# Transformer block followed by a second context-attention layer and RMS normalisation

A Trainium2 kernel in raw Bass, and a series of changes to it. Each change is traced through the code, then its result is given.

The kernel normalises 2048 tokens, runs self-attention and cross-attention with sixteen heads in groups of four, then a feed-forward part and a second attention layer over the context. The tensor engine computes projections, scores and weighted values in PSUM, the scalar engine copies and exponentiates, the vector engine takes maxima, remainders and norms, and gpsimd sets constants, adds biases and loads the context keys. Query and key projections are split into a high part and a remainder, staged in a ring of four slots, stored to DRAM, and loaded back per group as stacked rows for two 64-row tiles. Each engine has its own instruction stream, and counted semaphores such as `pool_step`, `rest_done`, `part_out`, `k_in` and `w_in["k2"]` order writers before readers.

## The inputs

The reference program's inputs, by name, type and shape:

~~~text
x: float32 [2, 1024, 256]
ctx_1024: float32 [2, 77, 256]
L0_xattn_Wq1: float32 [256, 256]
L0_xattn_Wkv1: float32 [256, 512]
L0_xattn_Wo1: float32 [256, 256]
L0_xattn_bo1: float32 [256]
L0_xattn_Wq2: float32 [256, 256]
L0_xattn_Wkv2: float32 [256, 512]
L0_xattn_Wo2: float32 [256, 256]
L0_xattn_bo2: float32 [256]
L0_xattn_Wff1: float32 [256, 2048]
L0_xattn_bff1: float32 [2048]
L0_xattn_Wff2: float32 [1024, 256]
L0_xattn_bff2: float32 [256]
L0_xattn_ln1_s: float32 [256]
L0_xattn_ln1_b: float32 [256]
L0_xattn_ln2_s: float32 [256]
L0_xattn_ln2_b: float32 [256]
L0_xattn_ln3_s: float32 [256]
L0_xattn_ln3_b: float32 [256]
L1_xattn_Wq: float32 [256, 256]
L1_xattn_bq: float32 [256]
L1_xattn_Wk: float32 [256, 256]
L1_xattn_bk: float32 [256]
L1_xattn_Wv: float32 [256, 256]
L1_xattn_bv: float32 [256]
L1_xattn_Wfc: float32 [256, 256]
L1_xattn_bfc: float32 [256]
L1_xattn_norm_w: float32 [256]
~~~

## The kernel

This version passes the check below. Parts that the changes do not touch are left out, as marked.

~~~python
from contextlib import ExitStack
import numpy as np
import concourse.bass as bass
from concourse import mybir
F32 = mybir.dt.float32
F32R = mybir.dt.float32r
I32 = mybir.dt.int32
ACT = mybir.ActivationFunctionType
ALU = mybir.AluOpType
AX = mybir.AxisListType
P = 128
B, S, D = 2, 1024, 256
T = B * S
NC = D // P
TILES = T // P
BLK = 512
BLOCKS = T // BLK
TPB = BLK // P
H, DH = 16, 16
HG = 4
GROUPS = B * H // HG
GPB = GROUPS // B
KC = S // P
CTX = 77
CTXP = 96
CTXE = CTX + 1
F = 4 * D
FC = F // P
TILE_ROWS, HT = 64, 2
HP = HG // HT
PARTS = 2
RING = 4
HID_RING = 4
FF_LAG = 3
ROWS = 3 * DH
MROW = ROWS
KROWS = ROWS + PARTS
SCALE = 64 ** -0.5
L1_SCALE = 1.0 / 16.0
LN_EPS = 1e-5
RMS_EPS = 1e-8
Q_RUNS = ((0, 2), (2, 1))
K_RUNS = ((0, 1), (1, 2))
RUNS = HT * len(Q_RUNS)
HEADS = (0, 2, 1, 3)
COL_LN = 0
COL_FF = 12
COL_BQ, COL_BK, COL_BV = 28, 30, 32
N_COLS = 34
ROW_BO1, ROW_BO2, ROW_BFF2, ROW_W, ROW_BFC = range(5)
def build(nc, a):
    with ExitStack() as ctx:
        ends, sizes = {}, {}
        def sb(name, shape, dt=F32):
            t = ctx.enter_context(nc.sbuf_tensor(name, shape, dt))
            ends[name] = nc.sbuf_base
            sizes[name] = int(np.prod(shape[1:])) * mybir.dt.size(dt)
            return t
        def over(name, old, shape, dt, start=0):
            return nc.alloc_sbuf_tensor_at(name, shape, dt, offset=ends[old] - sizes[old] + start)
        def sem(name):
            return ctx.enter_context(nc.semaphore(name))
        def scratch(name, shape, dt):
            return nc.dram_tensor(name, shape, dt).ap()
# ... lines 65 to 91 left out
        def ring(v):
            return v[:, 0:RING * PARTS * BLK].rearrange("p (s i n) -> p s i n", s=RING, i=PARTS)
# ... lines 94 to 120 left out
        ps = ctx.enter_context(nc.psum_tensor("ps", [P, 8, BLK], F32))
        ST, PV, MISC = 4, 6, 7
        CHAIN = 2
# ... lines 124 to 153 left out
        IDENTS_SET, V_PADS_SET, STACK_SET, CONSTS = 2, 4, 8, 15
        block = ctx.enter_context(nc.Block())
        LN1, ATT1, LN2, ATT2, LN3, X3 = range(6)
        LAST_PAIR = GROUPS // 2 - 1
        def num(g):
            return 2 * g[0] + g[1]
        def after(g):
            return (g[0], 1) if g[1] == 0 else (g[0] + 1, 0)
        Q2_SLOT = (0, 2, 1, 3)
        def q2_slot(G, half):
            return qs[:, Q2_SLOT[G % 4], half, :, :]
        def rows_of(tile, n):
            return slice(TILE_ROWS * tile, TILE_ROWS * tile + n)
        def max_rows(tile):
            return slice(TILE_ROWS * tile + MROW, TILE_ROWS * tile + KROWS)
        TURNS = [(LN1, blk) for blk in range(BLOCKS)]
# ... lines 170 to 172 left out
        def turn_bank(phase, blk, c):
            if phase == LN1:
                return 2 * (blk % 2) + c
            return c if (phase, blk) == (ATT1, BLOCKS - 1) else CHAIN + c
        def out_bank(k):
            return CHAIN + k % 2 if k < 2 * TILES else WIDE[k % TPB]
        def proj_bank(u):
            return (4 if u < PROJ_2 else CHAIN) + u % 2
        def part(u):
            return (part_1 if u < PROJ_2 else part_2)[:, u % RING, :, 0:width(u)]
        CHAIN_1, CHAIN_2 = 17, 12
        TAIL = (1, 1, 1, 1, 1, 2, 1, 2, 1, 2, 2, 2)
        AHEAD, FIRST_S2 = 6, (0, 1, 0, 1, 0, 1, 0, 1) * 2
        UNITS = 8
        def pieces(G, n):
            if G == 0:
                return 1 if n in (1, 3, 5) else 0
            return 1 if G >= GROUPS - 3 and n % 2 == 0 else 0
        FF_PIECES = (1, 2, 2, 2, 2, 1, 1, 1)
        assert sum(TAIL) == CHAIN_1 == AHEAD + sum(FIRST_S2) + sum(pieces(0, n) for n in range(UNITS))
        assert sum(FF_PIECES) == CHAIN_2 == sum(pieces(G, n) for G in range(1, GROUPS) for n in range(UNITS))
        LINEAR, GATE, WIDE = 4, 5, (0, 1, 6, 7)
        def x3_step(n):
            blk, i = divmod(n - FF_LAG - FC, FC)
            return (blk, i) if 0 <= blk < BLOCKS - 1 and n < FC * BLOCKS + FF_LAG else (0, None)
        def chunk_used(eng, n):
            blk, f = divmod(n, FC)
            if f == FC - 1:
                eng.wait_ge(y_full, 2 * TILES + TPB * (blk + 1))
            else:
                eng.wait_ge(narrowed, (FC - 1) * blk + f + 1)
        def st_bank(g, k, h):
            tail = isinstance(g[0], int) and g == (LAST_PAIR, 1) and k >= LEAD
            return (ST, ST + 1, 0, 1)[h] if tail else ST + h % 2
        EARLY = 2
        LEAD = 4
        PROJ = [(k, o, blk) for blk in range(2) for k in "qk" for o in range(NC)]
# ... lines 210 to 215 left out
        FIRST_PAIR = 2
        SETUP_1, SETUP_2 = 6, 5
        def first_of(blk):
            return TPB * blk if blk < 2 else PROJ_K2 + TPB * (blk - 2)
        def width(u):
            return B * CTX if PROJ[u][0] == "k2" else BLK
        def advance(chain, n):
            for _ in range(n):
                next(chain)
        def parts_stored(eng, upto):
            for slot in range(RING):
                eng.wait_ge(part_out[slot], 16 * len(range(slot, upto, RING)))
        @block.sync
        def _(eng):
            def chunks(w):
                return w.rearrange("(c p) n -> p c n", p=P)
            x_v = a["x"].rearrange("b (t p) d -> p (b t) d", p=P)
            def load_x(blk):
                eng.dma_start(x[:, TPB * blk:TPB * blk + TPB, :], x_v[:, TPB * blk:TPB * blk + TPB, :]).then_inc(x_in[blk], 16)
            load_x(0)
            eng.dma_start(cols[:, :], a["cols"]).then_inc(w_in["cols"], 16)
            eng.dma_start(wq1[:, :, :], chunks(a["Wq1"])).then_inc(w_in["wqkv1"], 16)
            eng.dma_start(wkv1[:, :, :], chunks(a["Wkv1"])).then_inc(w_in["wqkv1"], 16)
            for blk in range(1, BLOCKS):
                load_x(blk)
            eng.dma_start(ctxT[:, :, :], chunks(a["ctxT"])).then_inc(w_in["ctx"], 16)
            eng.dma_start(wq2[:, :, :], chunks(a["Wq2"])).then_inc(w_in["w2"], 16)
            eng.dma_start(wkv2[:, :, :], chunks(a["Wkv2"])).then_inc(w_in["w2"], 16)
            for t, n in ((wql, "Wq"), (wkT, "WkT"), (wvT, "WvT"), (wfcT, "WfcT")):
                eng.dma_start(t[:, :, :], chunks(a[n])).then_inc(w_in["wl1"], 16)
            eng.dma_start(rows[:, :, :], a["rows"].partition_broadcast(P)).then_inc(w_in["rows"], 16)
            eng.dma_start(wo1[:, :, :], chunks(a["Wo1"])).then_inc(w_in["wo1"], 16)
            def store_parts(u):
                kind, o, blk = PROJ[u]
                eng.wait_ge(rest_done, u + 1)
                slot = u % RING
                if kind == "k2":
                    dst = k2_d[o]
                elif kind == "k":
                    dst = k_d[NC * (blk // 2) + o, :, :, BLK * (blk % 2):BLK * (blk % 2) + BLK]
                else:
                    dst = {"q": q_d, "q2": q2_d}[kind][blk % 2, NC * (blk // 2) + o]
                eng.dma_start(dst.rearrange("i r n -> r i n"), part(u)).then_inc(part_out[slot], 16)
            def store_v(t):
                eng.wait_ge(v_done, t + 2)
                b, kc, pair = t // KC, t % KC, t // 2 % 2
                eng.dma_start(v_d[:, kc:kc + 2, GPB * P * b:GPB * P * b + GPB * P],
                              vstage[:, 2 * pair:2 * pair + 2, :, :].rearrange("p t h d -> p t (h d)")).then_inc(v_out[pair], 16)
            def load_stack(dst, src, gg, runs, done):
                for tile in range(HT):
                    at = HG * gg + HP * tile
                    for i, n in runs:
                        rows = src[0:n].rearrange("i (r h) n -> (i r) h n", r=DH)[:, at:at + HP, :]
                        row = TILE_ROWS * tile + DH * i
                        eng.dma_start(dst[row:row + DH * n, :, :].bitcast(F32).rearrange("r h n -> r (h n)"),
                                      rows.rearrange("r h n -> r (h n)")).then_inc(done, 16)
            def load_group(g):
                pair, slot = g
                def of(d):
                    return d[bass.ds(pair, 1)].rearrange("o i p n -> (o i) p n")
                load_stack(stack[:, 2 + slot, :, :], of(k_d), slot, K_RUNS, k_in[slot])
                for h in range(2):
                    load_stack(qs[:, slot, h, :, :], of(q_d[h]), slot, Q_RUNS, q_in[h][slot])
            def load_v(g):
                G, slot = num(g), g[1]
                eng.dma_start(v1[:, slot, :, :], v_d[:, :, bass.ds(P * G, P)]).then_inc(v_in[slot], 16)
            def load_max(g, half):
                G, slot = num(g), g[1]
                eng.wait_ge(m_copied, 2 * G + half + 1)
                n = PARTS * HP * TPB
                for tile in range(HT):
                    eng.dma_start(qs[max_rows(tile), slot, half, :, :].bitcast(F32).rearrange("i h n -> i (h n)"),
                                  mT[n * tile:n * tile + n, half, :]).then_inc(m_in[half], 16)
            def v_stored(tiles):
                for s in range(2):
                    eng.wait_ge(v_out[s], 16 * tiles // 4)
            for blk in range(BLOCKS):
                if blk == 2:
                    parts_stored(eng, PROJ_B0)
                    eng.wait_ge(pool_step, STACK_SET)
                    load_group((0, 0))
                    v_stored(KC)
                    load_v((0, 0))
                    for u in range(PROJ_B0, PROJ_K2):
                        store_parts(u)
                for i in range(TPB):
                    store_parts(first_of(blk) + i)
                    if i % 2 == 1:
                        store_v(TPB * blk + i - 1)
                if blk == 2:
                    load_group((0, 1))
                    load_v((0, 1))
            parts_stored(eng, PROJ_2)
            v_stored(TILES)
            load_max((0, 0), 0)
            eng.dma_start(wo2[:, :, :], chunks(a["Wo2"])).then_inc(w_in["wo2"], 16)
            eng.dma_start(wff1[:, :, :], chunks(a["Wff1"])).then_inc(w_in["wff"], 16)
            eng.dma_start(wff2[:, :, :], chunks(a["Wff2"])).then_inc(w_in["wff"], 16)
            def self_group(g, loads):
                n = after(g)
# ... lines 316 to 329 left out
            def load_q2(G, halves=(0, 1)):
                for h in halves:
                    load_stack(q2_slot(G, h), q2_d[h, G // 2], G % 2, Q_RUNS, q2_in[h][G % 4])
            def load_max_2(G):
                eng.wait_ge(m_copied, 2 * GROUPS + G + 1)
                n = PARTS * HP * KC
                for tile in range(HT):
                    eng.dma_start(stack[max_rows(tile), Q2_SLOT[G % 4], :, :].bitcast(F32).rearrange("i h n -> i (h n)"),
                                  mT[n * tile:n * tile + n, G % 2, :]).then_inc(m2_in[G % 4], 16)
            half = PROJ_2 + 2 * NC
            for u in range(PROJ_2, half):
# ... lines 341 to 357 left out
                if G + 2 < GROUPS:
                    load_max_2(G + 2)
                if G + 4 < GROUPS:
                    load_q2(G + 4, (1,))
            out_v = a["out"].rearrange("b (t p) d -> p (b t) d", p=P)
            for blk in range(BLOCKS):
                if blk < BLOCKS - 1:
                    eng.wait_ge(l_out, TPB * (blk + 1))
                else:
                    eng.wait_ge(l_last, TPB)
                eng.dma_start(out_v[:, TPB * blk:TPB * blk + TPB, :], x[:, TPB * blk:TPB * blk + TPB, :]).then_inc(y_out, 16)
            eng.wait_ge(y_out, 16 * BLOCKS)
        @block.gpsimd
        def _(eng):
            done = [0]
            def alone(ins):
                done[0] += 1
                ins.then_inc(pool_step, 1)
                eng.wait_ge(pool_step, done[0])
            alone(eng.memset(ident[:, :], 0.0))
            alone(eng.affine_select(out=ident[:, :], in_=ident[:, :], compare_op=ALU.not_equal, fill=1.0, base=0,
                                    pattern=[[-1, P]], channel_multiplier=1))
            alone(eng.memset(vstage[:, :, :, :], 0.0))
            alone(eng.memset(vstage[:, :, :, DH:DH + 1], 1.0))
            alone(eng.memset(ones[:, :], 1.0))
            alone(eng.memset(mpart[:, :, :], 0.0))
            upper = [slice(TILE_ROWS * tile + 32, TILE_ROWS * tile + 64) for tile in range(HT)]
            for half in upper:
                alone(eng.memset(stack[half, 2:4, :, :].bitcast(F32), 1.0))
            alone(eng.memset(k2[:, :, :, :, :].bitcast(F32), 0.0))
            for half in upper:
                alone(eng.memset(k2[half, :, :, :, 0:CTX].bitcast(F32), 1.0))
            alone(eng.memset(v2[:, :, :, :], 0.0))
            alone(eng.memset(v2[0:CTX, :, :, :].rearrange("p b g (h d) -> p (b g) h d", h=HG)[:, :, :, DH:DH + 1], 1.0))
            alone(eng.memset(vw[:, :, :], 0.0))
            alone(eng.memset(p1T[:, :, :], 0.0))
            assert done[0] == CONSTS
            eng.wait_ge(w_in["rows"], 16)
            for n, row in enumerate((ROW_BO1, ROW_BO2, ROW_BFF2)):
                for blk in range(BLOCKS):
                    eng.wait_ge(tok_ready, TPB * (BLOCKS * n + blk + 1))
                    xb = x[:, TPB * blk:TPB * blk + TPB, :]
                    eng.tensor_tensor(xb, xb, rows[:, row:row + 1, :].to_broadcast([P, TPB, D]), ALU.add).then_inc(bias_added, 1)
                if n == 1:
                    eng.wait_ge(w_in["wff"], 32)
                    eng.wait_ge(pv_done, 16 * GROUPS)
                    for f in range(0, FC, 2):
                        hi, w = wff2_hi[:, f:f + 2, :], wff2[:, f:f + 2, :]
                        eng.tensor_copy(hi, w).then_inc(w2_split, 1)
                        eng.wait_ge(w2_split, f + 1)
                        eng.tensor_tensor(wff2_lo[:, f:f + 2, :], w, hi.bitcast(F32), ALU.subtract).then_inc(w2_split, 1)
                        eng.wait_ge(w2_split, f + 2)
                if n == 0:
                    parts_stored(eng, PROJ_K2)
                    for b in range(B):
                        for o in range(NC):
                            for gg in range(2):
                                for tile in range(HT):
                                    for i, m in K_RUNS:
                                        row, at = TILE_ROWS * tile + DH * i, HG * gg + HP * tile
                                        eng.dma_start(k2[row:row + DH * m, b, 2 * o + gg, :, 0:CTX].bitcast(F32),
                                                      k2_d[o, 0:m, :, CTX * b:CTX * b + CTX].rearrange(
                                                          "i (r h) n -> (i r) h n", r=DH)[:, at:at + HP, :]
                                                      ).then_inc(w_in["k2"], 16)
            for blk in range(BLOCKS - 1):
                for i in range(TPB * blk, TPB * blk + TPB):
                    eng.wait_ge(l_scaled, i + 1)
                    eng.tensor_tensor(x[:, i, :], x[:, i, :], rows[:, ROW_W, :], ALU.mult).then_inc(l_out, 1)
        @block.tensor
        def _(eng):
            def by_group(i, c):
                b, j = divmod(i, KC)
                start = 2 * TPB * P * (NC * b + c) + P * j
                return tok[:, :, :].rearrange("p t d -> p (t d)")[:, start:start + P]
            def turn(phase, blk):
                k = TURNS.index((phase, blk))
# ... lines 434 to 440 left out
                elif phase != LN1:
# ... lines 442 to 447 left out
                    if phase in (ATT1, ATT2):
                        eng.wait_ge(att_done, EARLY + 2 * GROUPS * n + 2 * GPB * (b + 1))
                elif k >= 2:
                    eng.wait_ge(turn_done, 2 * k - 2)
# ... lines 452 to 463 left out
            def turned(phase, blk):
                eng.wait_ge(turn_done, 2 * TURNS.index((phase, blk)) + 2)
# ... lines 466 to 476 left out
            def values(t):
                if t >= 2:
                    eng.wait_ge(v_done, t - 1)
                for c in range(NC):
                    mm_ = eng.matmul(ps[:, 6 + t % 2, 0:D], xT[:, c, P * t:P * t + P], wkv1[:, c, D:2 * D],
                                     start=(c == 0), stop=(c == NC - 1))
                mm_.then_inc(v_full, 1)
            def scores(g, j, first=False):
# ... lines 485 to 487 left out
                if j == 0:
                    eng.wait_ge(k_in[slot], 16 * RUNS * (g[0] + 1))
                if j in (0, 8):
                    eng.wait_ge(q_in[half][slot], 16 * RUNS * (g[0] + 1))
                for i in range(2):
                    n = 32 * G + 2 * j + i
# ... lines 494 to 502 left out
            eng.sem_inc(out_turned, EARLY)
            eng.wait_ge(pool_step, IDENTS_SET)
            turn(LN1, 0)
            eng.wait_ge(w_in["wqkv1"], 32)
            for blk in range(2):
                turned(LN1, blk)
# ... lines 509 to 513 left out
            turn(LN1, BLOCKS - 1)
            eng.wait_ge(w_in["ctx"], 16)
            eng.wait_ge(w_in["w2"], 32)
            for u in range(PROJ_B0, PROJ_K2):
                project(u)
            turned(LN1, BLOCKS - 1)
            first_scores = (part for j in range(16 - LEAD) for part in scores((0, 0), j, first=True))
            def tile_of_scores():
                for _ in range(2):
                    next(first_scores, None)
# ... lines 524 to 532 left out
            def setup(m, n, terms):
# ... lines 534 to 544 left out
                tile_of_scores()
            eng.wait_ge(w_in["wl1"], 64)
            cut = [slice(CTX * b, CTX * b + CTX) for b in range(B)]
            for b in range(B):
# ... lines 549 to 552 left out
            eng.wait_ge(su_done, SETUP_1)
            eng.wait_ge(pool_step, CONSTS)
            eng.wait_ge(m_step, 2)
            eng.transpose(ps[0:96, MISC, 0:P], mpart[:, 0, :], ident[:, :]).then_inc(m_turned, 1)
# ... lines 557 to 559 left out
            setup(P, B * CTX, [(bq_wide[:, c, :], kT[:, c, :]) for c in range(NC)])
            eng.wait_ge(w_in["rows"], 16)
            for b in range(B):
                setup(CTX, D, [(vT[:, c, cut[b]], wfcT[:, c, :]) for c in range(NC)]
# ... lines 564 to 566 left out
            def chain(n, b):
                att, ln, w = ((ATT1, LN2, wo1), (ATT2, LN3, wo2))[n]
                eng.wait_ge(w_in[("wo1", "wo2")[n]], 16)
                if (n, b) == (0, 0):
                    eng.wait_ge(s_red, 32 * GROUPS)
                for blk in (2 * b, 2 * b + 1):
                    turn(att, blk)
                    yield
                turned(att, 2 * b + 1)
                for i in range(KC):
                    k = TILES * n + KC * b + i
                    if i >= 2:
                        eng.wait_ge(y_added, k - 1)
                    t = i % TPB
                    for c in range(NC):
                        mm_ = eng.matmul(ps[:, out_bank(k), 0:D], attT[i // TPB][:, c, P * t:P * t + P], w[:, c, :],
                                         start=(c == 0), stop=(c == NC - 1))
                    mm_.then_inc(y_full, 1)
                    yield
                for blk in (2 * b, 2 * b + 1):
                    turn(ln, blk)
                    yield
                    if n == 0:
                        turned(ln, blk)
                        for o in range(NC):
                            project(PROJ_2 + NC * blk + o)
                            yield
                if n == 0:
                    yield
            def scores_t(g, k, h, first=False):
                G, slot = num(g), g[1]
                half, kc = divmod(k, KC)
                if kc == 0 and h == 0:
                    eng.wait_ge(m_in[half], 16 * HT * (G + 1))
                if st_bank(g, k, 2) == ST:
                    if not (first and k == 0 and h < 2):
# ... lines 603 to 610 left out
                eng.matmul(ps[:, st_bank(g, k, h), :], stack[rows_of(tile, KROWS), 2 + slot, q, P * kc:P * kc + P],
                           qs[rows_of(tile, KROWS), slot, half, q, :], start=True, stop=True).then_inc(st_full, 1)
            def weigh(g, k):
                G, slot = num(g), g[1]
# ... lines 615 to 630 left out
            def turn_max(g, half):
                e = 2 * num(g) + half
                eng.wait_ge(m_step, 2 * e + 2)
                eng.wait_ge(att_done, EARLY + e - 1)
                eng.transpose(ps[0:96, MISC, 0:P], mpart[:, half, :], ident[:, :]).then_inc(m_turned, 1)
            def step(g, k, lead=True, first=False):
                G = num(g)
# ... lines 638 to 655 left out
            def before(g):
                return (g[0], 0) if g[1] == 1 else (g[0] - 1, 1)
# ... lines 658 to 677 left out
            def scores_2(G, m):
                b, slot = G // GPB, Q2_SLOT[G % 4]
                half, t0 = divmod(2 * m, TPB)
                if t0 == 0:
                    eng.wait_ge(q2_in[half][G % 4], 16 * RUNS * (G // 4 + 1))
                n = KC // 2 * G + m
                if n >= 1:
# ... lines 685 to 692 left out
            def scores_t2(G, n):
                b, (half, h) = G // GPB, divmod(n, HG)
                if n == 0:
                    eng.wait_ge(m2_in[G % 4], 16 * HT * (G // 4 + 1))
                eng.wait_ge(exp_done, 64 * GROUPS + UNITS * G + n - 1)
                tile, q = divmod(HEADS[h], HP)
                eng.matmul(ps[0:CTXP, ST + h % 2, :], k2[rows_of(tile, KROWS), b, G % GPB, q, :],
                           qs[rows_of(tile, KROWS), Q2_SLOT[G % 4], half, q, :], start=True, stop=True).then_inc(st_full, 1)
            def weigh_2(G, half):
                b = G // GPB
                eng.wait_ge(exp_done, 64 * GROUPS + UNITS * G + 4 * half + 4)
                eng.wait_ge(out_copied, 2 * GROUPS + 2 * G + half)
                for h in range(HG):
                    mm_ = eng.matmul(ps[32 * h:32 * h + 32, PV, :], v2[0:CTXP, b, G % GPB, 32 * h:32 * h + 32],
                                     probs[0:CTXP, half, h, :], start=True, stop=True)
                mm_.then_inc(pv_done, 1)
# ... lines 709 to 716 left out
            def turn_max_2(G):
                eng.wait_ge(m_step, 4 * GROUPS + 2 * G + 2)
                eng.wait_ge(att_done, EARLY + 2 * GROUPS + max(2 * G - 3, 0))
                eng.transpose(ps[0:96, MISC, 0:P], mpart[:, G % 2, :], ident[:, :]).then_inc(m_turned, 1)
# ... lines 721 to 725 left out
                if n == 0 and G >= 1:
                    turn_out_2(G - 1, 0)
                if n == 1 and G >= 1:
                    weigh_2(G - 1, 1)
                if n == 2 and G + 1 < GROUPS:
                    turn_max_2(G + 1)
                if n == 5 and G >= 1:
                    turn_out_2(G - 1, 1)
                if n == 5 and G < GROUPS:
                    weigh_2(G, 0)
            after_self = chain(0, 1)
            advance(after_self, AHEAD)
            eng.wait_ge(w_in["k2"], 16 * RUNS * B * GPB)
            for n, count in enumerate(FIRST_S2):
                G, t = divmod(n, KC)
                if t % 2 == 0:
                    scores_2(G, t // 2)
                if (G, t) == (1, 3):
                    turn_max_2(0)
                advance(after_self, count)
            after_cross = chain(1, 0)
            for G in range(GROUPS):
                for n in range(UNITS):
                    cross_unit(G, n)
                    advance(after_self if G == 0 else after_cross, pieces(G, n))
# ... lines 751 to 842 left out
        def _(eng):
            def turn_copy(phase, blk):
                for c in range(NC):
                    eng.wait_ge(turn_full, 2 * TURNS.index((phase, blk)) + c + 1)
                    src = ps[:, turn_bank(phase, blk, c), :]
                    if phase in (ATT1, ATT2):
                        eng.activation(attT[blk % 2][:, c, :], src, ACT.Copy).then_inc(turn_done, 1)
                    elif phase == X3:
                        eng.activation(xT[:, c, BLK * blk:BLK * blk + BLK], src, ACT.Copy).then_inc(turn_done, 1)
                    else:
                        i = COL_LN + 4 * (LN1, LN2, LN3).index(phase)
                        eng.activation(xT[:, c, BLK * blk:BLK * blk + BLK], src, ACT.Identity,
                                       scale=cols[:, i + c:i + c + 1], bias=cols[:, i + 2 + c:i + 3 + c]).then_inc(turn_done, 1)
            def high(u):
                n, slot = width(u), u % RING
                eng.wait_ge(pj_full, u + 1)
                if u >= RING:
                    eng.wait_ge(part_out[slot], 16 * (u // RING))
                eng.activation(part(u)[:, 0, :].bitcast(F32R), ps[:, proj_bank(u), 0:n], ACT.Copy).then_inc(hi_done, 1)
            def values(t):
                eng.wait_ge(v_full, t + 1)
                if t >= 4 and t % 2 == 0:
                    eng.wait_ge(v_out[t // 2 % 2], 16 * (t // 4))
                eng.activation(vstage[:, t % 4, :, 0:DH], ps[:, 6 + t % 2, 0:D].rearrange("p (h d) -> p h d", h=H),
                               ACT.Copy).then_inc(v_done, 1)
            eng.wait_ge(w_in["cols"], 16)
            turn_copy(LN1, 0)
            eng.wait_ge(pool_step, V_PADS_SET)
            for blk in range(BLOCKS):
                if blk == 2:
                    turn_copy(LN1, BLOCKS - 1)
# ... lines 874 to 881 left out
            def max_copy(e, half):
                eng.wait_ge(m_turned, e + 1)
                eng.activation(mT[0:PARTS * HG * TPB, half, :], ps[0:PARTS * HG * TPB, MISC, 0:P], ACT.Copy).then_inc(m_copied, 1)
            su = [0]
            def setup_done(dst, m, n, bias=None, view=lambda v: v):
                k = su[0]
                su[0] += 1
                eng.wait_ge(su_full, k + 1)
                src = view(ps[0:m, 6 + k % 2, 0:n])
                if bias is None:
                    eng.activation(dst, src, ACT.Copy).then_inc(su_done, 1)
                else:
                    eng.activation(dst, src, ACT.Identity, bias=bias).then_inc(su_done, 1)
            eng.wait_ge(pool_step, CONSTS)
            for b in range(B):
                setup_done(v2[0:CTX, b, :, :].rearrange("p g (h d) -> p (g h) d", h=HG)[:, :, 0:DH], CTX, D,
# ... lines 898 to 907 left out
            def chain(n, b):
                att, ln = ((ATT1, LN2), (ATT2, LN3))[n]
                for blk in (2 * b, 2 * b + 1):
                    turn_copy(att, blk)
                    yield
                for _ in range(KC):
                    yield
                u = PROJ_2 + 2 * NC * b
                for blk in (2 * b, 2 * b + 1):
                    turn_copy(ln, blk)
                    yield
                    if n == 0:
                        for o in range(NC):
                            high(u)
                            u += 1
                            yield
                if n == 0:
                    yield
            def exps(g, k, pr, first=False):
                G = num(g)
# ... lines 928 to 932 left out
            def out_copy(e, half):
                eng.wait_ge(pv_done, 8 * e + 8)
                eng.wait_ge(out_turned, EARLY + e - 1)
                eng.activation(outT[:, half, :], ps[:, PV, :], ACT.Copy).then_inc(out_copied, 1)
            def step(g, k, lead=True, first=False):
                G = num(g)
# ... lines 939 to 967 left out
            def w1_high(f):
                eng.activation(wff1_hi[:, :, :, f, :], wff1_v[:, :, :, f, :], ACT.Copy).then_inc(w1_hi, 1)
            def x_high(blk):
                if blk == 1:
# ... lines 972 to 975 left out
                eng.activation(x_hi[blk % 2][:, :, :], xT[:, :, BLK * blk:BLK * blk + BLK],
                               ACT.Copy).then_inc(x_hi_done, 1)
            def max_copy_2(G):
                eng.wait_ge(m_turned, 2 * GROUPS + G + 1)
                if G >= 2:
                    eng.wait_ge(m2_in[(G - 2) % 4], 16 * HT * ((G - 2) // 4 + 1))
                eng.activation(mT[0:PARTS * HG * KC, G % 2, :], ps[0:PARTS * HG * KC, MISC, 0:P], ACT.Copy).then_inc(m_copied, 1)
            def exp_2(G, n):
                half, h = divmod(n, HG)
# ... lines 985 to 988 left out
            def out_copy_2(G, half):
                e = 2 * GROUPS + 2 * G + half
                eng.wait_ge(pv_done, 16 * GROUPS + 2 * G + half + 1)
                eng.wait_ge(out_turned, EARLY + e - 1)
                eng.activation(outT[:, half, :], ps[:, PV, :], ACT.Copy).then_inc(out_copied, 1)
            def cross_unit(G, n):
                if G < GROUPS:
# ... lines 996 to 1013 left out
            for n in range(6):
                cross_unit(GROUPS, n)
                if n == 0:
                    eng.wait_ge(w_in["wff"], 32)
                    eng.wait_ge(st_full, 64 * GROUPS + UNITS * GROUPS)
                    w1_high(0)
# ... lines 1020 to 1023 left out
            def hid_high(n):
                eng.wait_ge(hid_done, n + 1)
                if n >= HID_RING:
                    chunk_used(eng, n - HID_RING)
                eng.activation(hid_hi[:, n % HID_RING, :], hid[:, n % 2, :], ACT.Copy).then_inc(hid_hi_done, 1)
            parts_stored(eng, len(PROJ))
            after_cross = chain(1, 1)
# ... lines 1031 to 1050 left out
            def l1_exps(blk):
                eng.wait_ge(l_max, 2 * (blk + 1))
                for t in range(TPB):
                    eng.activation(s1[:, blk, t, :], s1[:, blk, t, :], ACT.Exp, scale=L1_SCALE, bias=nm1[:, blk, t:t + 1],
                                   accum_out=sum1[:, blk, t:t + 1]).then_inc(l_exp, 1)
            def l1_turn_copy(blk):
                eng.wait_ge(l_turned, blk + 1)
                eng.activation(p1T[0:CTX, blk, :], ps[0:CTX, LINEAR + blk % 2, :], ACT.Copy).then_inc(l_pT, 1)
            def l1_squares(blk):
                for t in range(TPB):
# ... lines 1061 to 1065 left out
            def l1_scale(blk):
                eng.wait_ge(l_root, blk + 1)
                for t in range(TPB):
                    y = x[:, TPB * blk + t, :]
                    eng.activation(y, y, ACT.Copy, scale=rms[:, blk, t:t + 1]).then_inc(l_scaled, 1)
            last = BLOCKS - 1
            for blk in range(last):
# ... lines 1073 to 1087 left out
        def _(eng):
            steps = [0]
            def begin(ins):
                steps[0] += 1
                ins.then_inc(dve_step, 1)
                return steps[0]
            def link(ins):
                eng.wait_ge(dve_step, begin(ins))
            under_way = [iter(())]
            def tick():
                next(under_way[0], None)
            def finish_norm():
                for _ in under_way[0]:
                    pass
            def root_steps(v, y, w, h, scale, e, ready=None):
                for out, ops in ((w, (v, scale, e, ALU.mult, ALU.add)), (h, (w, -0.5, None, ALU.mult)),
                                 (y.bitcast(I32), (w.bitcast(I32), -0.5, float(0x5F3759DF), ALU.mult, ALU.add))):
                    at = begin(eng.tensor_scalar(out, *ops))
                    yield
                    eng.wait_ge(dve_step, at)
                for i in range(3):
                    for in0, in1 in ((y, y), (w, h)):
                        at = begin(eng.tensor_tensor(w, in0, in1, ALU.mult))
                        yield
                        eng.wait_ge(dve_step, at)
                    ins = eng.scalar_tensor_tensor(out=y, in0=w, scalar=1.5, in1=y, op0=ALU.add, op1=ALU.mult)
                    if i == 2 and ready is not None:
# ... lines 1115 to 1117 left out
                    yield
                    eng.wait_ge(dve_step, at)
            def stats(n, blk, t):
                k = BLOCKS * n + blk
# ... lines 1122 to 1130 left out
                yield from root_steps(mv[:, s, :, 1], rstd[:, s, :], var[:, s, :], half_var[:, s, :], 1.0, LN_EPS)
                for t in range(TPB):
                    i = TPB * blk + t
                    eng.tensor_scalar(tok[:, i, :], x[:, i, :], mv[:, s, t, 0:1], rstd[:, s, t:t + 1],
                                      ALU.subtract, ALU.mult).then_inc(tok_ready, 1)
                    yield
            def norm(n, blk):
                for _ in norm_steps(n, blk):
                    pass
            def remainder(u):
                n = width(u)
                eng.wait_ge(hi_done, u + 1)
                eng.tensor_tensor(part(u)[:, 1, :].bitcast(F32R), ps[:, proj_bank(u), 0:n], part(u)[:, 0, :],
                                  ALU.subtract).then_inc(rest_done, 1)
            def reduce_tile(g, j, i):
                G = num(g)
                half, jj = divmod(j, 8)
                eng.wait_ge(s_full, 32 * G + 2 * j + i + 1)
                k = HP * TPB * (1 - i) + jj
                eng.tensor_reduce(mm[:, half, k:k + 1], ps[:, 2 * i:2 * i + 2, :], AX.XY, ALU.max).then_inc(s_red, 1)
            def reduce_(g, j):
                for i in range(2):
                    reduce_tile(g, j, i)
            def split_max(e, s, n):
                hi, lo = (mpart[:, s, 0:PARTS * n].rearrange("p (t i n) -> p t i n", t=HT, i=PARTS)[:, :, i, :] for i in range(PARTS))
                m = mm[:, s, 0:n].rearrange("p (t n) -> p t n", t=HT)
                eng.tensor_scalar(hi.bitcast(F32R), m, -1.0, None, ALU.mult).then_inc(m_step, 1)
                eng.wait_ge(m_step, 2 * e + 1)
                eng.scalar_tensor_tensor(out=lo.bitcast(F32R), in0=m, scalar=-1.0, in1=hi,
                                         op0=ALU.mult, op1=ALU.subtract).then_inc(m_step, 1)
            def maxima(g, half):
                G = num(g)
                e = 2 * G + half
                eng.wait_ge(s_red, 32 * G + 16 * half + 16)
                split_max(e, half, 16)
# ... lines 1166 to 1181 left out
            for u in range(PROJ_B0, PROJ_K2):
                remainder(u)
            eng.wait_ge(pool_step, CONSTS)
            eng.wait_ge(w_in["cols"], 16)
            for c in range(NC):
                eng.tensor_scalar(bq_wide[:, c, :], ones[:, :], cols[:, COL_BQ + c:COL_BQ + c + 1], None,
# ... lines 1188 to 1209 left out
            def chain(n, b):
                for _ in range(2):
                    yield
                for i in range(KC):
                    blk, t = divmod(KC * b + i, TPB)
                    add(n, KC * b + i)
                    tick()
                    if t > 0:
                        eng.wait_ge(y_added, TILES * n + KC * b + i)
                        stats(n + 1, blk, t - 1)
                        tick()
                    if t == TPB - 1:
                        eng.wait_ge(y_added, TILES * n + KC * b + i + 1)
                        stats(n + 1, blk, t)
                        finish_norm()
                        under_way[0] = norm_steps(n + 1, blk)
                        if n == b or blk % 2 == 1:
                            finish_norm()
                    tick()
                    yield
                    tick()
                u = PROJ_2 + 2 * NC * b
                for i in range(2):
                    if i > 0:
                        finish_norm()
                    yield
                    if n == 0:
                        for o in range(NC):
                            remainder(u)
                            u += 1
                            yield
                if n == 0:
                    yield
# ... lines 1243 to 1255 left out
            def before(g):
                return (g[0], 0) if g[1] == 1 else (g[0] - 1, 1)
            def attended(g, half):
# ... lines 1259 to 1261 left out
                r = rec[:, half, :].rearrange("p (t h) -> p t h", t=TPB)
                eng.reciprocal(r, v[:, :, :, DH]).then_inc(rec_done, 1)
                eng.wait_ge(rec_done, e + 1)
                pair = g[0] % (GROUPS // 2) if isinstance(g[0], int) else g[0]
# ... lines 1266 to 1268 left out
                dst = dst.rearrange("p (t x) -> p t x", t=TPB)[:, :, 64 * g[1]:64 * g[1] + 64].rearrange("p t (h d) -> p t h d", h=HG)
                eng.tensor_tensor(dst, v[:, :, :, 0:DH], r.unsqueeze(3).to_broadcast([P, TPB, HG, DH]), ALU.mult).then_inc(att_done, 1)
            by_group = tok[:, :, :].rearrange("p t d -> p (t d)")
            def self_group(g, lead=True, chain=None):
# ... lines 1273 to 1289 left out
            def w1_low(f):
                lo, w, hi = (v[:, :, :, f, :] for v in (wff1_lo, wff1_v, wff1_hi))
                eng.wait_ge(w1_hi, f + 1)
                eng.tensor_tensor(lo, w, hi.bitcast(F32), ALU.subtract).then_inc(w1_lo, 1)
            def x_low(blk):
                cut = slice(BLK * blk, BLK * blk + BLK)
                eng.wait_ge(x_hi_done, blk + 1)
                eng.tensor_tensor(x_lo[:, :, cut], xT[:, :, cut], x_hi[blk % 2][:, :, :].bitcast(F32), ALU.subtract).then_inc(x_lo_done, 1)
            def reduce_2(G, m):
                n = KC // 2 * G + m
                eng.wait_ge(s2_full, n + 1)
                half, t0 = divmod(2 * m, TPB)
                dst = mm[:, G % 2, :].rearrange("p (a f q t) -> p a f q t", a=HT, f=2, q=HP)[:, :, half, :, t0:t0 + 2]
                eng.tensor_reduce(dst, ps[:, 0:HT, 0:HG * CTXE].rearrange("p a (q t n) -> p a q t n", q=HP, t=2)[:, :, :, :, 0:CTX],
                                  AX.X, ALU.max).then_inc(s2_red, 1)
                tick()
                if m == KC // 2 - 1:
                    eng.wait_ge(s2_red, KC // 2 * (G + 1))
                    split_max(2 * GROUPS + G, G % 2, 32)
            def attended_2(G, half):
                attended((GROUPS // 2 + G // 2, G % 2), half)
                tick()
            def cross_unit(G, n):
                if G + 2 < GROUPS and n % 2 == 0:
                    reduce_2(G + 2, n // 2)
                if n == 1 and G >= 1:
# ... lines 1316 to 1347 left out
            def hid_low(n):
                eng.wait_ge(hid_hi_done, n + 1)
                eng.tensor_tensor(hid_lo[:, n % HID_RING, :], hid[:, n % 2, :], hid_hi[:, n % HID_RING, :].bitcast(F32),
                                  ALU.subtract).then_inc(hid_lo_done, 1)
# ... lines 1352 to 1368 left out
            def l1_root(blk):
                eng.wait_ge(l_sq, TPB * (blk + 1))
                for _ in root_steps(ss1[:, blk, :], rms[:, blk, :], ms[:, blk, :], half_ms[:, blk, :], 1.0 / D, RMS_EPS, l_root):
                    pass
# ... lines 1373 to 1403 left out
            for t in range(TPB):
                y = x[:, TPB * last + t, :]
                eng.scalar_tensor_tensor(out=y, in0=y, scalar=rms[:, last, t:t + 1],
                                         in1=rows[:, ROW_W, :], op0=ALU.mult, op1=ALU.mult).then_inc(l_last, 1)
def kernel(**inputs):
    import numpy as np
    import concourse.bacc as bacc
    from concourse.bass_utils import run_bass_kernel_spmd
    v = {k: np.asarray(t) for k, t in inputs.items()}
    l0 = {k[len("L0_xattn_"):]: t for k, t in v.items() if k.startswith("L0_xattn_")}
    l1 = {k[len("L1_xattn_"):]: t for k, t in v.items() if k.startswith("L1_xattn_")}
    def by_feature(w):
        return w.reshape(D, NC, P // DH, DH).transpose(0, 1, 3, 2).reshape(D, D)
    def columns(t):
        return t.reshape(-1, P).T
    arrays = {
        "x": v["x"],
        "ctxT": v["ctx_1024"].transpose(2, 0, 1).reshape(D, B * CTX),
        "cols": np.concatenate(
            [columns(l0[n]) for n in ("ln1_s", "ln1_b", "ln2_s", "ln2_b", "ln3_s", "ln3_b", "bff1")]
            + [columns(l1[n]) for n in ("bq", "bk", "bv")], axis=1),
        "rows": np.stack([l0["bo1"], l0["bo2"], l0["bff2"], l1["norm_w"], l1["bfc"]]),
        "Wq": l1["Wq"], "WkT": l1["Wk"].T, "WvT": l1["Wv"].T, "WfcT": l1["Wfc"].T,
    }
    arrays.update({n: l0[n] for n in ("Wo1", "Wo2", "Wff1", "Wff2")})
# ... lines 1429 to 1434 left out
    aps = {n[3:]: nc.dram_tensor(n, t.shape, mybir.dt.from_np(t.dtype), kind="ExternalInput").ap()
           for n, t in arrays.items()}
    aps["out"] = nc.dram_tensor("out", (B, S, D), F32, kind="ExternalOutput").ap()
# ... lines 1438 to 1441 left out
~~~

## The check

Each version is built for the chip and then run in the instruction-level simulator with its race detector on. The run must end, and the outputs must be finite and agree with the reference within bounds. A version can fail by a data race (a PSUM bank conflict among them), a semaphore race, a deadlock, NaN or inf, wrong values, a read of memory that it has not written, or a refusal by the build. The simulator fills memory that was never written with NaN and refuses most reads of bytes that still belong to an earlier tile.

## Change 1, to the kernel above

~~~diff
--- before.py
+++ after.py
@@ -263,7 +263,7 @@
                               vstage[:, 2 * pair:2 * pair + 2, :, :].rearrange("p t h d -> p t (h d)")).then_inc(v_out[pair], 16)
             def load_stack(dst, src, gg, runs, done):
                 for tile in range(HT):
-                    at = HG * gg + HP * tile
+                    at = HT * HP * tile + HP * gg
                     for i, n in runs:
                         rows = src[0:n].rearrange("i (r h) n -> (i r) h n", r=DH)[:, at:at + HP, :]
                         row = TILE_ROWS * tile + DH * i
@@ -411,14 +411,13 @@
                     parts_stored(eng, PROJ_K2)
                     for b in range(B):
                         for o in range(NC):
-                            for gg in range(2):
-                                for tile in range(HT):
-                                    for i, m in K_RUNS:
-                                        row, at = TILE_ROWS * tile + DH * i, HG * gg + HP * tile
-                                        eng.dma_start(k2[row:row + DH * m, b, 2 * o + gg, :, 0:CTX].bitcast(F32),
-                                                      k2_d[o, 0:m, :, CTX * b:CTX * b + CTX].rearrange(
-                                                          "i (r h) n -> (i r) h n", r=DH)[:, at:at + HP, :]
-                                                      ).then_inc(w_in["k2"], 16)
+                            for tile in range(HT):
+                                for i, m in K_RUNS:
+                                    row, at = TILE_ROWS * tile + DH * i, HT * HP * tile
+                                    eng.dma_start(k2[row:row + DH * m, b, 2 * o:2 * o + 2, :, 0:CTX].bitcast(F32).rearrange("r g q n -> r (g q) n"),
+                                                  k2_d[o, 0:m, :, CTX * b:CTX * b + CTX].rearrange(
+                                                      "i (r h) n -> (i r) h n", r=DH)[:, at:at + HT * HP, :]
+                                                  ).then_inc(w_in["k2"], 16)
             for blk in range(BLOCKS - 1):
                 for i in range(TPB * blk, TPB * blk + TPB):
                     eng.wait_ge(l_scaled, i + 1)
@@ -735,7 +734,7 @@
                     weigh_2(G, 0)
             after_self = chain(0, 1)
             advance(after_self, AHEAD)
-            eng.wait_ge(w_in["k2"], 16 * RUNS * B * GPB)
+            eng.wait_ge(w_in["k2"], 16 * RUNS * B * NC)
             for n, count in enumerate(FIRST_S2):
                 G, t = divmod(n, KC)
                 if t % 2 == 0:
@@ -1413,7 +1412,7 @@
     l0 = {k[len("L0_xattn_"):]: t for k, t in v.items() if k.startswith("L0_xattn_")}
     l1 = {k[len("L1_xattn_"):]: t for k, t in v.items() if k.startswith("L1_xattn_")}
     def by_feature(w):
-        return w.reshape(D, NC, P // DH, DH).transpose(0, 1, 3, 2).reshape(D, D)
+        return w.reshape(D, NC, 2, HT, HP, DH).transpose(0, 1, 5, 3, 2, 4).reshape(D, D)
     def columns(t):
         return t.reshape(-1, P).T
     arrays = {
~~~

The change reorders the heads in `by_feature`, takes them at new offsets in `load_stack`, and merges the `k2` loads of two groups into one DMA. Two things are to be checked: whether the rows `load_stack` and the `k2` loads take are the heads of their group, and whether the `k2` DMAs raise `w_in["k2"]` to exactly the value the tensor engine awaits.

`by_feature` now views each 128-column chunk as group 2, tile `HT` 2, head `HP` 2, `DH` 16, and transposes it to feature, tile, group, head. Among the eight slots that `"i (r h) n -> (i r) h n"` exposes, head 4·group + 2·tile + j sits at slot 4·tile + 2·group + j. `load_stack` reads two slots from 4·tile + 2·gg, so group 0, tile 1 reads slots 4 and 5, which hold heads 2 and 3. The `k2` DMA of tile 1 reads slots 4 to 7, and `"r g q n -> r (g q) n"` gives heads 2 and 3 to group `2 * o`, heads 6 and 7 to the next. Both loads place the heads of their group.

The `k2` loops run `B` 2, `NC` 2, `HT` 2 and two `K_RUNS`: 16 DMAs at 16 each, 256 in all. `RUNS` is 4, so the wait `16 * RUNS * B * NC` asks for 256. The awaited value is the sum of every increment, so it is reached, and only after all sixteen transfers have landed.

Verdict: it passes the check.

Result: the version passed the check.

## Change 2, on top of change 1

~~~diff
--- before.py
+++ after.py
@@ -263,7 +263,7 @@
                               vstage[:, 2 * pair:2 * pair + 2, :, :].rearrange("p t h d -> p t (h d)")).then_inc(v_out[pair], 16)
             def load_stack(dst, src, gg, runs, done):
                 for tile in range(HT):
-                    at = HT * HP * tile + HP * gg
+                    at = HG * gg + HP * tile
                     for i, n in runs:
                         rows = src[0:n].rearrange("i (r h) n -> (i r) h n", r=DH)[:, at:at + HP, :]
                         row = TILE_ROWS * tile + DH * i
@@ -367,6 +367,7 @@
                     eng.wait_ge(l_last, TPB)
                 eng.dma_start(out_v[:, TPB * blk:TPB * blk + TPB, :], x[:, TPB * blk:TPB * blk + TPB, :]).then_inc(y_out, 16)
             eng.wait_ge(y_out, 16 * BLOCKS)
+        IDENTS_SET, V_PADS_SET, CONSTS = 2, 4, 15
         @block.gpsimd
         def _(eng):
             done = [0]
@@ -414,7 +415,7 @@
                             for tile in range(HT):
                                 for i, m in K_RUNS:
                                     row, at = TILE_ROWS * tile + DH * i, HT * HP * tile
-                                    eng.dma_start(k2[row:row + DH * m, b, 2 * o:2 * o + 2, :, 0:CTX].bitcast(F32).rearrange("r g q n -> r (g q) n"),
+                                    eng.dma_start(k2[row:row + DH * m, b, 2 * o:2 * o + 2, :, 0:CTX].rearrange("r g q n -> r (g q) n"),
                                                   k2_d[o, 0:m, :, CTX * b:CTX * b + CTX].rearrange(
                                                       "i (r h) n -> (i r) h n", r=DH)[:, at:at + HT * HP, :]
                                                   ).then_inc(w_in["k2"], 16)
@@ -734,7 +735,7 @@
                     weigh_2(G, 0)
             after_self = chain(0, 1)
             advance(after_self, AHEAD)
-            eng.wait_ge(w_in["k2"], 16 * RUNS * B * NC)
+            eng.wait_ge(w_in["k2"], 16 * RUNS * B * GPB)
             for n, count in enumerate(FIRST_S2):
                 G, t = divmod(n, KC)
                 if t % 2 == 0:
@@ -1412,7 +1413,7 @@
     l0 = {k[len("L0_xattn_"):]: t for k, t in v.items() if k.startswith("L0_xattn_")}
     l1 = {k[len("L1_xattn_"):]: t for k, t in v.items() if k.startswith("L1_xattn_")}
     def by_feature(w):
-        return w.reshape(D, NC, 2, HT, HP, DH).transpose(0, 1, 5, 3, 2, 4).reshape(D, D)
+        return w.reshape(D, NC, P // DH, DH).transpose(0, 1, 3, 2).reshape(D, D)
     def columns(t):
         return t.reshape(-1, P).T
     arrays = {
~~~

The change restores the earlier head order and `w_in["k2"]` wait, keeps the merged `k2` DMAs but drops their `F32` bitcast, and restates three constants. Two things are to be checked: whether the merged DMAs raise `w_in["k2"]` to `16 * RUNS * B * GPB`, and whether the heads they place in each group of `k2` match those `load_stack` places in `qs`.

The gpsimd loops over `b`, `o`, `tile` and `K_RUNS` issue 2·2·2·2 = 16 DMAs, each adding 16 to `w_in["k2"]`: 256. The tensor engine awaits `16 * RUNS * B * GPB`, which is 16·4·2·4 = 512, and no other printed line adds to that semaphore. Before this wait it has advanced `chain(0, 1)` by `AHEAD`, 6: two turns and four output tiles of batch 1. The other four tiles and every `weigh_2` stand behind the wait. The vector engine leaves the norm of block 2 under way and steps it by `tick()` around its next `add` and `reduce_2` calls, which need those tiles and `s2_full` from behind the wait; gpsimd's bias add of block 2 needs `tok_ready` 28 from that norm, and the scalar engine's `out_copy_2` needs `pv_done` 129 from `weigh_2`. Gpsimd has no `k2` DMA left, so nothing frees the tensor engine.

For group 0, tile 1, `load_stack` reads slots from `HG * gg + HP * tile`, 2 and 3, while the merged DMA gives `k2` slots 4 and 5. These are different heads, a second fault. The first read of `k2` stands behind the wait, so the stall is met first.

Verdict: it deadlocks.

Result: the version deadlocked.

~~~text
DeadlockException: Deadlock detected!
simulate(): machine quiescent with 13 timeline(s) still parked — deadlock:
  The program has branches, so an instruction said to be still to come may never run.
  Core 0: PE is stuck at I-2664 (EventSemaphore, just before kernel.py:690): k2_in (Sem113) is 256 and must be >= 512. Everything found on this core that adds to it has run; PL I-509 (DMACopy, kernel.py:418) is the last in program order.
  Core 0: PL is stuck at I-515 (TensorTensor, kernel.py:401): tok_ready (Sem147) is 24 and must be >= 28. DVE I-7309 (TensorScalarPtr, kernel.py:1134) would add 1, but comes 23 instructions after I-7266, where DVE is stuck; 23 more instructions would add to it.
  Core 0: DVE is stuc
~~~

## Change 3, on top of change 1

~~~diff
--- before.py
+++ after.py
@@ -292,7 +292,6 @@
             for blk in range(BLOCKS):
                 if blk == 2:
                     parts_stored(eng, PROJ_B0)
-                    eng.wait_ge(pool_step, STACK_SET)
                     load_group((0, 0))
                     v_stored(KC)
                     load_v((0, 0))
@@ -367,6 +366,7 @@
                     eng.wait_ge(l_last, TPB)
                 eng.dma_start(out_v[:, TPB * blk:TPB * blk + TPB, :], x[:, TPB * blk:TPB * blk + TPB, :]).then_inc(y_out, 16)
             eng.wait_ge(y_out, 16 * BLOCKS)
+        IDENTS_SET, V_PADS_SET, CONSTS = 2, 4, 15
         @block.gpsimd
         def _(eng):
             done = [0]
~~~

The change removes the sync engine's wait for `pool_step` to reach `STACK_SET` before `load_group((0, 0))`, and restates three constants before the gpsimd block. Two things are to be checked: whether the remaining waits order the memsets of `stack` before the DMAs that write the same rows, and whether the restated constants match the count of `alone` calls their waiters rely on.

Gpsimd's seventh and eighth `alone` calls set `stack[half, 2:4, :, :]` to 1.0 over partitions 32–63 and 96–127. `load_group((0, 0))` writes `stack[:, 2 + slot, :, :]`: for tile 0, the run `(1, 2)` of `K_RUNS` starts at row 16 and covers 32 rows, 16 to 47. Rows 32–47 of plane 2 are therefore written by both.

Before that DMA the sync engine waits on `rest_done`, `v_done` and `part_out`. Behind `v_done` the scalar engine has waited for `V_PADS_SET`, 4, and the tensor engine starts from `IDENTS_SET`, 2. The vector engine's `CONSTS` wait follows the remainders of units from `PROJ_B0` on, which the sync engine stores only after this load. The chain thus proves four pool steps, while the memset of rows 32–63 is step 7. It may land after the DMA and replace key rows by 1.0: a write-write race on `stack`.

The restated values are 2, 4 and 15, the same as above the block. Calls 2 and 4 finish the identity and the value pads, and `assert done[0] == CONSTS` confirms 15. That place holds.

Verdict: it fails with a data race.

Result: the version failed with a data race.

~~~text
RaceCondition: Single-core race (core 0)
WRITE(stack) without proper synchronization with prior op WRITE(stack) which is Pool instruction #12, but this WRITE is only synchronized with Pool instructions through #9. The current op is SDMA packets on HWDGE queue of SP (qSPDynamicHW) engines 0,1,2,3,4,5,6,7,8,9,10,11,12,13,14,15 (#29 on engine 0).
Prior Instruction I-462 :  PL Memset wait:S[pool_step]>=6 out=[dt.float32@stack_set+266240:[[8192, 32], [1, 4096]]] mode=Const constant=1065353216  update:S[pool_step]++1
Current Instruction I-107 :  SP DMACopy out=[dt.float32@stack_set+135168:[[8192, 32], [1, 2048]]] in=[dt.float32@k_parts_set:[[8192, 32], [1, 2048]]] queue=qSPDynamicHW mode=Copy oob_is_err=True cce_op=AluOpType.bypass single_packet=False ant_dge_precooked=True  update:S[k_in0]+=16
~~~

## Change 4, to the kernel above

~~~diff
--- before.py
+++ after.py
@@ -263,7 +263,7 @@
                               vstage[:, 2 * pair:2 * pair + 2, :, :].rearrange("p t h d -> p t (h d)")).then_inc(v_out[pair], 16)
             def load_stack(dst, src, gg, runs, done):
                 for tile in range(HT):
-                    at = HG * gg + HP * tile
+                    at = HT * HP * tile + HP * gg
                     for i, n in runs:
                         rows = src[0:n].rearrange("i (r h) n -> (i r) h n", r=DH)[:, at:at + HP, :]
                         row = TILE_ROWS * tile + DH * i
~~~

The change alters the offset `at` in `load_stack`, so that tile 1 of the first group and tile 0 of the second group of a chunk take their heads from a different place in the stored projections. Two things are to be checked: whether the heads loaded into `stack` and `qs` for a group are those whose values `v1` holds, and whether the `q2_d` heads loaded into `qs` are those the gpsimd DMAs place in `k2`.

`by_feature` is unchanged: it orders a chunk's columns as `DH` by eight heads, so slot h of `"i (r h) n -> (i r) h n"` is head h of the chunk. The new `at = HT * HP * tile + HP * gg` is 4·tile + 2·gg. Group 0 now takes heads 0, 1 for tile 0 and 4, 5 for tile 1; group 1 takes 2, 3 and 6, 7. The values keep their order: `load_v` reads columns `P * G` onward, four heads of 32 columns, so group 0 still has heads 0 to 3. Queries and keys in `stack` and `qs` agree with each other, but the weights of heads 4 and 5 multiply the values of heads 2 and 3.

For cross-attention, `load_q2` uses the same `load_stack`, while gpsimd still fills `k2` from `HG * gg + HP * tile`. In group 0, tile 1, that is slots 2 and 3 against 4 and 5 in `qs`; in group 1, tile 0, slots 4 and 5 against 2 and 3. `scores_t2` multiplies keys of one head by queries of another. DMA counts and waits are untouched, so the kernel ends with wrong attention outputs.

Verdict: it gives wrong values.

Result: the version gave wrong values.

~~~text
output 0 (2, 1024, 256): relative error 8.919e-01 (under 2e-2 is asked for); farthest at (1, 508, 53): -0.9042500853538513 for 5.123461723327637
~~~
